# A change to a kernel

A Trainium2 kernel in Tile. Each change is traced through the code before it is run; then its result is given, and at the end why.

## The inputs

From the reference program:

~~~python
kernel_name = 'mk_recurrent_d1_jaxref_r4_dee1c3'
_drawn_inputs = setup_inputs
def setup_inputs(seed: int=0):
    np.random.seed(seed)
    _w = jnp.asarray
    def _L0_attn_setup():
        import jax, jax.numpy as jnp
        import numpy as np
        B, S, H = (4, 512, 512)
        key = jax.random.key(seed)
        k1, k2, k3 = jax.random.split(key, 3)
        xav_qkv = float(np.sqrt(6.0 / (H + 3 * H)))
        xav_out = float(np.sqrt(6.0 / (H + H)))
        return {'hidden_states': jax.random.normal(k1, (B, S, H), dtype=jnp.float32), 'w_qkv': jax.random.uniform(k2, (3 * H, H), minval=-xav_qkv, maxval=xav_qkv, dtype=jnp.float32), 'b_qkv': jnp.zeros((3 * H,), dtype=jnp.float32), 'w_out': jax.random.uniform(k3, (H, H), minval=-xav_out, maxval=xav_out, dtype=jnp.float32), 'b_out': jnp.zeros((H,), dtype=jnp.float32)}
    _L0_attn_in = _L0_attn_setup()
    def _L0_ffn_setup():
        import jax, jax.numpy as jnp
        import numpy as np
        TOP_K = 2
        EPS = 1e-06
        key = jax.random.key(seed)
        ks = jax.random.split(key, 5)
        B, S, D, E = (4, 512, 512, 8)
        sd = 1.0 / np.sqrt(D)
        return {'x': jax.random.normal(ks[0], (B, S, D), jnp.float32), 'router_w': jax.random.normal(ks[1], (D, E), jnp.float32) * sd, 'router_b': jnp.zeros((E,), jnp.float32), 'expert_w': jax.random.normal(ks[2], (E, D, D), jnp.float32) * sd, 'expert_b': jnp.zeros((E, D), jnp.float32), 'proj_w': jax.random.normal(ks[3], (D, D), jnp.float32) * sd, 'proj_b': jnp.zeros((D,), jnp.float32), 'norm_w': jnp.ones((D,), jnp.float32)}
    _L0_ffn_in = _L0_ffn_setup()
    _d = {'L0_attn_hidden_states': _L0_attn_in['hidden_states'], 'L0_attn_w_qkv': _L0_attn_in['w_qkv'], 'L0_attn_b_qkv': _L0_attn_in['b_qkv'], 'L0_attn_w_out': _L0_attn_in['w_out'], 'L0_attn_b_out': _L0_attn_in['b_out'], 'L0_ffn_router_w': _L0_ffn_in['router_w'], 'L0_ffn_router_b': _L0_ffn_in['router_b'], 'L0_ffn_expert_w': _L0_ffn_in['expert_w'], 'L0_ffn_expert_b': _L0_ffn_in['expert_b'], 'L0_ffn_proj_w': _L0_ffn_in['proj_w'], 'L0_ffn_proj_b': _L0_ffn_in['proj_b'], 'L0_ffn_norm_w': _L0_ffn_in['norm_w']}
    _x0 = _d['L0_attn_hidden_states']
    _d['L0_attn_hidden_states'] = jax.random.normal(jax.random.fold_in(jax.random.key(seed), 1), (2, 1024, 512), dtype=_x0.dtype)
    del _x0
    return _d
def setup_inputs(seed=0):
    import zlib
    import numpy as np
    out = dict(_drawn_inputs(seed))
    spreads = {'L0_attn_b_qkv': (0.0, 0.1),
     'L0_attn_b_out': (0.0, 0.1),
     'L0_ffn_router_b': (0.0, 0.446),
     'L0_ffn_expert_b': (0.0, 0.8),
     'L0_ffn_proj_b': (0.0, 0.387),
     'L0_ffn_norm_w': (1.0, 0.2)}
    factors = {}
    for name, (base, spread) in spreads.items():
        noise = np.random.default_rng([zlib.crc32(name.encode()), seed]).standard_normal(out[name].shape)
        drawn = base * np.exp(spread * noise) if base else spread * noise
        out[name] = jnp.asarray(drawn.astype(out[name].dtype))
    for name, factor in factors.items():
        out[name] = (out[name] * factor).astype(out[name].dtype)
    return out
~~~

## The kernel

This version passes the check below.

~~~python
import math
from contextlib import ExitStack
import concourse.bass as bass
import concourse.tile as tile
from concourse import mybir
from concourse.bass import ds, ts
from concourse.masks import make_identity
from concourse._compat import with_exitstack
FP = mybir.dt.float32
BF = mybir.dt.bfloat16
I32 = mybir.dt.int32
AF = mybir.ActivationFunctionType
ALU = mybir.AluOpType
AX = mybir.AxisListType
ENG = mybir.EngineType
PSUM = bass.MemoryType.PSUM
DRAM = bass.MemoryType.DRAM
P = 128
LN_EPS = 1e-5
RMS_EPS = 1e-6
LOWEST = -3.0e38
@with_exitstack
def kernel_body(
    ctx: ExitStack,
    tc: tile.TileContext,
    hidden: bass.AP,
    w_qkvT: bass.AP,
    b_qkv: bass.AP,
    w_outT: bass.AP,
    b_out: bass.AP,
    router_w: bass.AP,
    router_b: bass.AP,
    expert_w: bass.AP,
    expert_b: bass.AP,
    proj_w: bass.AP,
    proj_b: bass.AP,
    norm_w: bass.AP,
    out: bass.AP,
):
    nc = tc.nc
    B, S, H = hidden.shape
    E = router_w.shape[1]
    KC = H // P
    NTOK = B * S
    NT = NTOK // P
    ST = S // P
    G = 4
    SH = S // 512
    NS = 2 * NT + E - 1
    NSP = NS + 1
    scale = 1.0 / math.sqrt(H)
    x_d = hidden.rearrange("b (t p) h -> p (b t) h", p=P)
    out_d = out.rearrange("b (t p) h -> p (b t) h", p=P)
    const = ctx.enter_context(tc.tile_pool(name="const", bufs=1))
    keep = ctx.enter_context(tc.tile_pool(name="keep", bufs=1))
    dram = ctx.enter_context(tc.tile_pool(name="dram", bufs=1, space=DRAM))
    ps_mm = ctx.enter_context(tc.tile_pool(name="ps_mm", bufs=4, space=PSUM))
    def pool(name, bufs=1, side="left", **where):
        guard = tc.tile_pool(name=name, bufs=bufs, side=side, reuse_waits="tile", **where)
        return guard, guard.__enter__()
    ps_guard, ps_big = pool("ps_big", bufs=2, space=PSUM)
    def close(guard):
        guard.__exit__(None, None, None)
    free = set()
    def traced():
        return nc.cur_bb.bb.instructions
    def keep_order():
        last = {}
        for ins in traced():
            if ins.name in free:
                continue
            if ins.engine in last:
                tc.add_manual_dep(
                    ins,
                    last[ins.engine],
                    mybir.DependencyInfo(
                        mybir.DependencyClass.NoSync, mybir.DependencyReason.DATA
                    ),
                    reason="written order",
                )
            last[ins.engine] = ins.name
    pe, dve, act, gps, sp = nc.tensor, nc.vector, nc.scalar, nc.gpsimd, nc.sync
    QP = P // 4
    def put(d, rows):
        sp.dma_start(d.rearrange("q p f -> p q f"), rows.rearrange("p (q f) -> p q f", q=4))
    def take(z, d):
        sp.dma_start(z.rearrange("p i f -> p (i f)"), d.rearrange("q (a i) f -> (q a) (i f)", i=4))
    def turn(dst, z, order="(a i)"):
        dve.transpose(
            dst.rearrange(f"p j {order} -> p i j a", a=QP),
            z.rearrange("p i (j b) -> p i j b", b=QP),
        )
    def spread(eng, z, rows):
        for q in range(4):
            eng.dma_start(
                z[ts(q, QP)], rows[:, ts(q, P)].rearrange("(i a) f -> a i f", a=QP)
            )
    def turn_w(dst, z):
        for r in range(KC):
            dve.transpose(
                dst[:, :, ts(r, P)].rearrange("p j (i a) -> p i j a", a=QP),
                z[:, ts(r, 4), :].rearrange("p i (j b) -> p i j b", b=QP),
            )
    def in_turn(a):
        return a.rearrange("p (q j b) -> p j q b", q=4, b=QP)
    def own(a):
        return a.rearrange("p (j q b) -> p j q b", q=4, b=QP)
    xnT = [keep.tile([P, KC, S], FP, tag=f"xnT{b}", name=f"xnT{b}") for b in range(B)]
    vo = [keep.tile([P, ST, H], FP, tag=f"vo{b}", name=f"vo{b}") for b in range(B)]
    wqk = keep.tile([P, KC, H], FP, name="wqk")
    PW = 2 * P
    NPB = ST // 2
    qT = keep.tile([P, NPB, KC, PW], FP, name="qT")
    wqkT = qT.rearrange("p k c f -> p (k c f)").rearrange("p (n f) -> p n f", f=H)
    xn_d = dram.tile([NTOK, H], FP, name="xn_d")
    ho_d = dram.tile([NS * P, H], FP, name="ho_d")
    raw_guard, raw = pool("raw", side="right")
    ln_guard, ln = pool("ln")
    E1 = E + 1
    HH = H // 2
    rwvo = ln.tile([P, KC, H + E1], FP, name="rwvo")
    rw = rwvo[:, :, HH : HH + E1]
    halves = ((0, HH), (HH + E1, HH))
    x = {}
    def load_x(t):
        x[t] = ln.tile([P, H], FP, tag="x", name=f"x{t}", bufs=8)
        sp.dma_start(x[t], x_d[:, t, :])
    wv_in = raw.tile([P, KC, H], FP, name="wv_in")
    wZ = [raw.tile([P, H // QP, P], FP, tag=f"wZ{i}", name=f"wZ{i}") for i in range(2)]
    wo = raw.tile([P, KC, H], FP, name="wo")
    bqkv = const.tile([P, 3, KC], FP, name="bqkv")
    bqk = const.tile([P, 2, KC], FP, name="bqk")
    def load_wv(c):
        sp.dma_start(wv_in[:, c, :], w_qkvT[ts(c, P), ts(2, H)])
    def load_wo(n):
        sp.dma_start(
            wo[:, :, ts(n, HH)], w_outT[:, ts(n, HH)].rearrange("(c p) h -> p c h", p=P)
        )
    act.dma_start(bqkv, b_qkv.rearrange("p (i c) -> p i c", i=3))
    act.dma_start(rw[:, :, 0:E], router_w.rearrange("(c p) e -> p c e", p=P))
    load_wv(0)
    load_wo(0)
    for c in range(1, KC):
        load_wv(c)
    for t in range(2):
        load_x(t)
    load_wo(1)
    spread(sp, wZ[0], w_qkvT[:, ts(0, H)])
    for t in range(2, 8):
        load_x(t)
    ident = const.tile([P, P], FP, name="ident")
    make_identity(nc, ident)
    for q in range(4):
        for j in range(KC):
            gps.tensor_copy(bqk[ts(q, QP), :, j], bqkv[ts(j, QP), 0:2, q])
    ln_eps = const.tile([P, 1], FP, name="ln_eps")
    gps.memset(ln_eps, LN_EPS)
    rms_eps = const.tile([P, 1], FP, name="rms_eps")
    gps.memset(rms_eps, RMS_EPS)
    order = const.tile([P, E], FP, name="order")
    for e in range(E):
        gps.memset(order[:, e : e + 1], float(E - e))
    ones = const.tile([P, P], FP, name="ones")
    gps.memset(ones, 1.0)
    rb = const.tile([P, E1], FP, name="rb")
    gps.dma_start(rb[:, 0:E], router_b.partition_broadcast(P))
    bo = const.tile([P, H], FP, name="bo")
    mv = const.tile([P, NT, 2], FP, name="mv")
    std = const.tile([P, NT], FP, name="std")
    rstd = const.tile([P, NT], FP, name="rstd")
    shift = const.tile([P, NT], FP, name="shift")
    lg1 = const.tile([P, NT, E1], FP, name="lg1")
    lg = lg1[:, :, 0:E]
    ssq = const.tile([P, NT], FP, name="ssq")
    rms = const.tile([P, NT], FP, name="rms")
    rrms = const.tile([P, NT], FP, name="rrms")
    u = const.tile([P, KC], FP, name="u")
    csc = const.tile([P, NT], FP, name="csc")
    wp = const.tile([P, 2, 2, NT], FP, name="wp")
    wgt, pos = wp[:, 0], wp[:, 1]
    tok = const.tile([P, NSP], I32, name="tok")
    wgt_m = const.tile([P, 2, NT], FP, name="wgt_m")
    posi_m = const.tile([P, 2, NT], I32, name="posi_m")
    esl = const.tile([P, NSP], I32, name="esl")
    upper = const.tile([P, P], FP, name="upper")
    gps.memset(upper, 1.0)
    gps.affine_select(
        out=upper, in_=upper, pattern=[[1, P]], base=0, channel_multiplier=-1,
        compare_op=ALU.is_gt, fill=0.0,
    )
    iota = const.tile([P, P], FP, name="iota")
    gps.iota(
        iota, [[1, P]], base=0, channel_multiplier=0, allow_small_or_imprecise_dtypes=True
    )
    mixed = const.tile([P, QP, 4], FP, name="mixed")
    gps.iota(
        mixed, [[1, QP], [QP, 4]], base=0, channel_multiplier=0,
        allow_small_or_imprecise_dtypes=True,
    )
    number = const.tile([P, 1], FP, name="number")
    gps.iota(
        number, [[0, 1]], base=0, channel_multiplier=1, allow_small_or_imprecise_dtypes=True
    )
    mix = const.tile([P, P], FP, name="mix")
    gps.tensor_scalar(mix, mixed.rearrange("p a i -> p (a i)"), number, None, ALU.is_equal)
    tpart = const.tile([P, 2, NT, 2], FP, name="tpart")
    gps.iota(
        tpart[:, :, :, 0], [[0, 2], [1, NT]], base=0, channel_multiplier=0,
        allow_small_or_imprecise_dtypes=True,
    )
    gps.iota(
        tpart[:, :, :, 1], [[0, 2], [0, NT]], base=0, channel_multiplier=1,
        allow_small_or_imprecise_dtypes=True,
    )
    carry = const.tile([P, E, NT], FP, name="carry")
    gps.memset(carry, 1.0)
    gps.memset(carry[:, :, 0:1], 0.0)
    def weighted(w_, bias, name):
        s_ = raw.tile([P, H], FP, tag="s", name=name, bufs=3)
        for c in range(KC):
            b_ = bias[:, c : c + 1]
            if c:
                dve.scalar_tensor_tensor(s_, w_[:, c, :], b_, s_, ALU.mult, ALU.add)
            else:
                dve.tensor_scalar(s_, w_[:, c, :], b_, None, ALU.mult)
        return s_
    def columns(s_, name):
        ps = ps_mm.tile([P, 512], FP, tag="mm", name=name)
        for c in range(KC):
            pe.matmul(
                ps[:, c : c + 1], lhsT=s_[:, ts(c, P)], rhs=ones[:, 0:1], start=True, stop=True
            )
        return ps[:, 0:KC]
    DIRECT = 4
    def norm(g):
        gs = ts(g, 2)
        two = (2 * g, 2 * g + 1)
        for t in two:
            st = ln.tile([P, 6], FP, tag="bnst", name=f"bnst{t}", bufs=4)
            dve.bn_stats(st, x[t])
            dve.bn_aggr(mv[:, t, :], st)
        act.activation(
            std[:, gs], mv[:, gs, 1:2].rearrange("p t o -> p (t o)"), AF.Sqrt, bias=ln_eps
        )
        dve.reciprocal(rstd[:, gs], std[:, gs])
        dve.scalar_tensor_tensor(
            shift[:, gs], mv[:, gs, 0:1].rearrange("p t o -> p (t o)"), -1.0, rstd[:, gs],
            ALU.mult, ALU.mult,
        )
        for t in two:
            scaled = dict(bias=shift[:, t : t + 1], scale=rstd[:, t : t + 1])
            if t < DIRECT:
                xw[t] = raw.tile([P, H], FP, tag="xw", name=f"xw{t}", bufs=DIRECT)
                act.activation(xw[t], x[t], AF.Identity, **scaled)
            xn_[t] = ln.tile([P, H], FP, tag="xn", name=f"xn{t}", bufs=5)
            act.activation(in_turn(xn_[t]), own(x[t]), AF.Identity, **scaled)
        if two[0] >= DIRECT:
            for t in two:
                xs[t] = dram.tile([4, P, P], FP, tag="xn_s", name=f"xn_s{t}", bufs=6)
                put(xs[t], xn_[t])
        for t in two:
            if t + 8 < NT:
                load_x(t + 8)
        for t in two:
            sp.dma_start(xn_d[ts(t, P), :], xn_[t])
        if two[0] >= DIRECT:
            for t in two:
                xz[t] = ln.tile([P, 4, P], FP, tag="xz", name=f"xz{t}", bufs=6)
                take(xz[t], xs.pop(t))
    xs, xz, xn_, xw = {}, {}, {}, {}
    def turn_x(t):
        dst = xnT[t // ST][:, :, ts(t % ST, P)]
        if t >= DIRECT:
            turn(dst, xz.pop(t))
            return
        ps = ps_mm.tile([P, 512], FP, tag="mm", name=f"xt{t}").rearrange(
            "p (j f) -> p j f", j=KC
        )
        for j in range(KC):
            pe.transpose(ps[:, j, :], xw[t][:, ts(j, P)], ident)
        dve.tensor_copy(dst, ps)
    wvT = {}
    def turn_wv(c):
        ps = ps_mm.tile([P, 512], FP, tag="mm", name=f"wvt{c}").rearrange(
            "p (o f) -> p o f", o=KC
        )
        for oc in range(KC):
            pe.transpose(ps[:, oc, :], wv_in[:, c, ts(oc, P)], ident)
        wvT[c] = raw.tile([P, KC, P], FP, name=f"wvT{c}")
        dve.tensor_copy(wvT[c], ps)
    def product_vo(n, hc):
        at_, size = halves[n]
        ps = ps_mm.tile([P, 512], FP, tag="mm", name=f"pvo{hc}_{n}")
        for c in range(KC):
            pe.matmul(
                ps[:, :size],
                lhsT=wvT[hc][:, c, :],
                rhs=wo[:, c, ts(n, HH)],
                start=(c == 0),
                stop=(c == KC - 1),
            )
        act.copy(rwvo[:, hc, at_ : at_ + size], ps[:, :size])
    turn_wv(0)
    turn_wv(1)
    for hc in range(KC):
        product_vo(0, hc)
        if hc + 2 < KC:
            turn_wv(hc + 2)
        if hc == 2:
            norm(0)
    turn_w(wqkT[:, 0:KC], wZ[0])
    product_vo(1, 0)
    norm(1)
    bb = raw.tile([P, KC], FP, name="bb")
    dve.tensor_tensor(bb, bqkv[:, 0, :], bqkv[:, 1, :], ALU.mult)
    product_vo(1, 1)
    sq_ = weighted(wqkT[:, 0:KC], bqk[:, 1], "sq")
    product_vo(1, 2)
    norm(2)
    product_vo(1, 3)
    pbb = ps_mm.tile([P, 512], FP, tag="mm", name="pbb")
    pe.matmul(pbb[:, 0:KC], lhsT=ones, rhs=bb, start=True, stop=True)
    dve.tensor_reduce(rb[:, E:E1], pbb[:, 0:KC], AX.X, ALU.add)
    turn_x(0)
    turn_x(1)
    dve.tensor_copy(rw[:, :, E], columns(sq_, "pw"))
    for t in range(NT):
        if t % 2 == 0 and t + 6 < NT:
            norm(t // 2 + 3)
        if t + 2 < NT:
            turn_x(t + 2)
        pv = ps_big.tile([P, 2, 512], FP, tag="big", name=f"pv{t}")
        for n, cols in enumerate((ds(0, HH + E1), ds(HH + E1, HH))):
            for c in range(KC):
                pe.matmul(
                    pv[:, n, : HH + E1 * (1 - n)],
                    lhsT=xnT[t // ST][:, c, ts(t % ST, P)],
                    rhs=rwvo[:, c, cols],
                    start=(c == 0),
                    stop=(c == KC - 1),
                )
        dst = vo[t // ST][:, t % ST, :].rearrange("p (n f) -> p n f", n=2)
        act.copy(dst, pv[:, :, 0:HH])
        dve.tensor_tensor(lg1[:, t, :], pv[:, 0, HH : HH + E1], rb, ALU.add)
        if t == 1:
            spread(sp, wZ[1], w_qkvT[:, ts(1, H)])
        if t == 2:
            gps.dma_start(bo, b_out.partition_broadcast(P))
        if t == 4:
            turn_w(wqkT[:, KC:], wZ[1])
        if t == 6:
            sk_ = weighted(wqkT[:, KC:], bqk[:, 0], "sk")
        if t == 8:
            vb = weighted(wo, bqkv[:, 2], "vb")
        if t == 9:
            dve.tensor_copy(u, columns(sk_, "pu"))
        if t == 11:
            pvb = ps_mm.tile([P, 512], FP, tag="mm", name="pvb")
            pe.matmul(pvb, lhsT=ones, rhs=vb, start=True, stop=True)
            dve.tensor_tensor(bo, pvb, bo, ALU.add)
            close(raw_guard)
            ew_guard, ewp = pool("ew", side="right")
            ew = ewp.tile([P, E, KC, H], FP, name="ew")
        if t == 12:
            for e in range(E):
                sp.dma_start(ew[:, e], expert_w[e].rearrange("(c p) f -> p c f", p=P))
    close(ln_guard)
    eb_guard, ebp = pool("eb", side="right")
    eb = ebp.tile([P, E, H], FP, name="eb")
    sp.dma_start(eb, expert_b.partition_broadcast(P))
    def queries(oc):
        ps = ps_big.tile([P, SH, 512], FP, tag="big", name=f"pq{oc}")
        for half in range(SH):
            for c in range(KC):
                pe.matmul(
                    ps[:, half, :],
                    lhsT=wqk[:, c, ts(oc, P)],
                    rhs=xnT[0][:, c, ts(half, 512)],
                    start=(c == 0),
                    stop=(c == KC - 1),
                )
        act.activation(
            qT[:, :, oc, :],
            ps.rearrange("p a (k f) -> p (a k) f", f=PW),
            AF.Identity,
            bias=u[:, oc : oc + 1],
        )
    def queries_of(k, bank):
        for oc in range(KC):
            ps = bank(f"pr{k}_{oc}")
            for c in range(KC):
                pe.matmul(
                    ps[:, :PW],
                    lhsT=wqk[:, c, ts(oc, P)],
                    rhs=xnT[1][:, c, ts(k, PW)],
                    start=(c == 0),
                    stop=(c == KC - 1),
                )
            act.activation(qT[:, k, oc, :], ps[:, :PW], AF.Identity, bias=u[:, oc : oc + 1])
    def product(hc):
        ps = ps_mm.tile([P, 512], FP, tag="mm", name=f"pqk{hc}")
        for c in range(KC):
            pe.matmul(
                ps,
                lhsT=wqkT[:, c, ts(hc, P)],
                rhs=wqkT[:, KC + c, :],
                start=(c == 0),
                stop=(c == KC - 1),
            )
        act.copy(wqk[:, hc, :], ps)
    rt_guard, rt = pool("rt")
    def bc(a):
        return a.unsqueeze(2).to_broadcast([P, NT, E])
    hot = rt.tile([P, 2, NT, E], FP, name="hot")
    def first_max(src, n):
        m = rt.tile([P, NT], FP, name=f"m{n}")
        dve.tensor_reduce(m, src, AX.X, ALU.max)
        key = rt.tile([P, NT, E], FP, name=f"key{n}")
        dve.tensor_tensor(key, src, bc(m), ALU.is_equal)
        dve.tensor_tensor(
            key, key, order.unsqueeze(1).to_broadcast([P, NT, E]), ALU.mult
        )
        km = rt.tile([P, NT], FP, name=f"km{n}")
        dve.tensor_reduce(km, key, AX.X, ALU.max)
        dve.tensor_tensor(hot[:, n], key, bc(km), ALU.is_equal)
        return m
    m1 = first_max(lg, 0)
    rest = rt.tile([P, NT, E], FP, name="rest")
    dve.scalar_tensor_tensor(rest, hot[:, 0], LOWEST, lg, ALU.mult, ALU.add)
    m2 = first_max(rest, 1)
    ex = rt.tile([P, NT], FP, name="ex")
    dve.tensor_tensor(ex, m2, m1, ALU.subtract)
    act.activation(ex, ex, AF.Exp)
    both = rt.tile([P, E, NT], FP, name="both")
    dve.tensor_tensor(both.rearrange("p e t -> p t e"), hot[:, 0], hot[:, 1], ALU.add)
    upto = rt.tile([P, E, NT], FP, name="upto")
    def flat(a):
        return a.rearrange("p a b -> p (a b)")
    dve.tensor_tensor_scan(flat(upto), flat(carry), flat(both), 0.0, ALU.mult, ALU.add)
    before = rt.tile([P, E, NT], FP, name="before")
    dve.tensor_tensor(before, upto, both, ALU.subtract)
    product(0)
    product(1)
    pk = ps_mm.tile([P, 512], FP, tag="mm", name="pk")
    pe.matmul(pk[:, 0:E], lhsT=ones, rhs=upto[:, :, NT - 1], start=True, stop=True)
    pr_ = ps_mm.tile([P, 512], FP, tag="mm", name="prank")
    pe.matmul(pr_[:, : E * NT], lhsT=upper, rhs=flat(both), start=True, stop=False)
    pe.matmul(pr_[:, : E * NT], lhsT=ones, rhs=flat(before), start=False, stop=True)
    cnt = rt.tile([P, E], I32, name="cnt")
    dve.tensor_scalar(cnt, pk[:, 0:E], float(P - 1), None, ALU.add)
    dve.tensor_scalar(cnt, cnt, 7, None, ALU.logical_shift_right)
    nsl = rt.tile([P, E], FP, name="nsl")
    dve.tensor_copy(nsl, cnt)
    end = rt.tile([P, E], FP, name="end")
    dve.tensor_tensor_scan(end, ones[:, 0:E], nsl, 0.0, ALU.mult, ALU.add)
    first = rt.tile([P, E], FP, name="first")
    dve.tensor_tensor(first, end, nsl, ALU.subtract)
    dve.tensor_scalar(first, first, float(P), None, ALU.mult)
    row = rt.tile([P, E, NT], FP, name="row")
    dve.tensor_tensor(
        row,
        pr_[:, : E * NT].rearrange("p (e t) -> p e t", e=E),
        first.unsqueeze(2).to_broadcast([P, E, NT]),
        ALU.add,
    )
    for n in range(2):
        dve.tensor_tensor(
            hot[:, n], hot[:, n], row.rearrange("p e t -> p t e"), ALU.mult
        )
    dve.tensor_reduce(pos, hot, AX.X, ALU.add)
    loi = rt.tile([P, 2, NT], I32, name="loi")
    dve.tensor_copy(loi, pos)
    dve.tensor_scalar(loi, loi, P - 1, None, ALU.bitwise_and)
    lo = rt.tile([P, 2, NT], FP, name="lo")
    dve.tensor_copy(lo, loi)
    hi = rt.tile([P, 2, NT], FP, name="hi")
    dve.tensor_tensor(hi, pos, lo, ALU.subtract)
    dve.tensor_scalar(hi, hi, 1.0 / P, None, ALU.mult)
    tsel = rt.tile([P, 2 * NT, 2, NSP], BF, name="tsel")
    hsel = rt.tile([P, 2 * NT, NSP], BF, name="hsel")
    dve.tensor_tensor(
        hsel,
        iota[:, 0:NSP].unsqueeze(1).to_broadcast([P, 2 * NT, NSP]),
        flat(hi).unsqueeze(2).to_broadcast([P, 2 * NT, NSP]),
        ALU.is_equal,
    )
    tp = tpart.rearrange("p n t k -> p (n t) k")
    for k in range(2):
        dve.tensor_tensor(
            tsel[:, :, k, :],
            hsel,
            tp[:, :, k].unsqueeze(2).to_broadcast([P, 2 * NT, NSP]),
            ALU.mult,
        )
    product(2)
    product(3)
    queries(0)
    pt_ = ps_mm.tile([P, 512], FP, tag="mm", name="ptok")
    LG = 8
    for g in range(2 * NT // LG):
        lsel = rt.tile([P, LG, P], BF, tag="lsel", name=f"lsel{g}", bufs=4)
        dve.tensor_tensor(
            lsel,
            mixed.rearrange("p a i -> p (a i)").unsqueeze(1).to_broadcast([P, LG, P]),
            flat(lo)[:, ts(g, LG)].unsqueeze(2).to_broadcast([P, LG, P]),
            ALU.is_equal,
        )
        for j in range(LG):
            i = g * LG + j
            pe.matmul(
                pt_[:, : 2 * NSP],
                lhsT=lsel[:, j, :],
                rhs=tsel[:, i].rearrange("p k s -> p (k s)"),
                start=(i == 0),
                stop=(i == 2 * NT - 1),
            )
    tk = rt.tile([P, 2, NSP], FP, name="tk")
    dve.tensor_copy(tk.rearrange("p k s -> p (k s)"), pt_[:, : 2 * NSP])
    dve.scalar_tensor_tensor(
        tok, tk[:, 0, :], float(P), tk[:, 1, :], ALU.mult, ALU.add
    )
    past = rt.tile([P, NSP, E], FP, name="past")
    dve.tensor_tensor(
        past,
        iota[:, 0:NSP].unsqueeze(2).to_broadcast([P, NSP, E]),
        end.unsqueeze(1).to_broadcast([P, NSP, E]),
        ALU.is_ge,
    )
    npast = rt.tile([P, NSP], FP, name="npast")
    dve.tensor_reduce(npast, past, AX.X, ALU.add)
    dve.tensor_scalar(esl, npast, float(E - 1), None, ALU.min)
    den2 = rt.tile([P, NT], FP, name="den2")
    dve.tensor_scalar(den2, ex, 1.0, None, ALU.add)
    dve.reciprocal(wgt[:, 0], den2)
    dve.tensor_tensor(wgt[:, 1], ex, wgt[:, 0], ALU.mult)
    dve.tensor_scalar(csc, lg1[:, :, E], scale, None, ALU.mult)
    close(rt_guard)
    queries(1)
    pm = ps_mm.tile([P, 512], FP, tag="mm", name="pm")
    pe.matmul(
        pm[:, : 4 * NT], lhsT=mix, rhs=wp.rearrange("p k n t -> p (k n t)"), start=True, stop=True
    )
    pm_ = pm[:, : 4 * NT].rearrange("p (k n t) -> p k n t", k=2, n=2)
    dve.tensor_copy(wgt_m, pm_[:, 0])
    dve.tensor_copy(posi_m, pm_[:, 1])
    for oc in range(2, KC):
        queries(oc)
    pw_guard, pwp = pool("pw")
    pw = pwp.tile([P, KC, H], FP, name="pw")
    mo_guard, mo = pool("mo", bufs=3)
    LR = 8
    regs, xg, xs, sz, gT = {}, {}, {}, {}, {}
    def expert_of(s):
        if s % LR == 0:
            n = min(LR, NS - s)
            was = len(traced())
            _, got = nc.values_load_multi_w_load_instructions(
                esl[0:1, s : s + n],
                engines=(ENG.PE, ENG.DVE),
                min_val=0,
                max_val=E - 1,
                skip_runtime_bounds_check_because="a count of comparisons, held below E",
            )
            regs.update({s + i: r for i, r in enumerate(got)})
            free.update(ins.name for ins in traced()[was:])
        return regs.pop(s)
    def gather(s):
        xg[s] = mo.tile([P, H], FP, tag="xg", name=f"xg{s}")
        gps.indirect_dma_start(
            out=xg[s],
            out_offset=None,
            in_=xn_d,
            in_offset=bass.IndirectOffsetOnAxis(ap=tok[:, s : s + 1], axis=0),
        )
    def put_s(s):
        xs[s] = dram.tile([4, P, P], FP, tag="xs", name=f"xs{s}", bufs=4)
        put(xs[s], xg.pop(s))
    def take_s(s):
        sz[s] = mo.tile([P, 4, P], FP, tag="sz", name=f"sz{s}")
        take(sz[s], xs.pop(s))
    def turn_s(s):
        gT[s] = mo.tile([P, KC, P], FP, tag="gT", name=f"gT{s}", bufs=2)
        turn(gT[s], sz.pop(s), "(i a)")
    def expert(s):
        r = expert_of(s)
        ph = ps_mm.tile([P, 512], FP, tag="mm", name=f"ph{s}")
        g_ = gT.pop(s)
        for c in range(KC):
            pe.matmul(
                ph,
                lhsT=g_[:, c, :],
                rhs=ew[:, ds(r, 1), c, :].rearrange("p e f -> p (e f)"),
                start=(c == 0),
                stop=(c == KC - 1),
            )
        h = mo.tile([P, H], FP, tag="h", name=f"h{s}")
        dve.tensor_tensor(
            h, ph, eb[:, ds(r, 1), :].rearrange("p e f -> p (e f)"), ALU.add
        )
        act.activation(h, h, AF.Silu)
        act.dma_start(ho_d[ts(s, P), :], h)
    steps = ((gather, 4), (put_s, 3), (take_s, 2), (turn_s, 1), (expert, 0))
    def pipeline(steps, i, n):
        for step, lead in steps:
            if 0 <= i + lead < n:
                step(i + lead)
    for s in range(-steps[0][1], NS):
        pipeline(steps, s, NS)
        if s == LR:
            for q in range(4):
                sp.dma_start(
                    pw[ts(q, QP)], proj_w[ts(q, P), :].rearrange("(j b) f -> b j f", b=QP)
                )
    close(mo_guard)
    close(eb_guard)
    close(ew_guard)
    KH = KC // 2
    NP = NT // 2
    at_guard, at = pool("at", bufs=2)
    cm_guard, cm = pool("cm", bufs=2)
    pb = cm.tile([P, H], FP, name="pb", bufs=1)
    nw = cm.tile([P, H], FP, name="nw", bufs=1)
    hg, cs, cz, ct, xr, y = {}, {}, {}, {}, {}, {}
    ps_, pz, pT, den, rden, base = {}, {}, {}, {}, {}, {}
    sw, tw = {}, {}
    def left(k):
        a_ = qT[:, k % NPB]
        return [a_[:, ds(h * KH, KH), ts(i, P)] for i in range(2) for h in range(2)]
    def right(b):
        return [xnT[b][:, ds(h * KH, KH), ts(n, 512)] for h in range(2) for n in range(2)]
    def sum_left(k):
        a11, a12, a21, a22 = left(k)
        w_ = at.tile([P, 3, KH, P], FP, tag="sw", name=f"sw{k}")
        s2, s3, s4 = (w_[:, i] for i in range(3))
        gps.tensor_tensor(s3, a11, a21, ALU.subtract)
        gps.tensor_tensor(a21, a21, a22, ALU.add)
        gps.tensor_tensor(s2, a21, a11, ALU.subtract)
        gps.tensor_tensor(s4, a12, s2, ALU.subtract)
        sw[k] = a21, s2, s3, s4
    def sum_right(b):
        b11, b12, b21, b22 = right(b)
        w_ = at.tile([P, 3, KH, 512], FP, tag="tw", name=f"tw{b}", bufs=1)
        t2, t3, t4 = (w_[:, i] for i in range(3))
        dve.tensor_tensor(t3, b22, b12, ALU.subtract)
        dve.tensor_tensor(b12, b12, b11, ALU.subtract)
        dve.tensor_tensor(t2, b22, b12, ALU.subtract)
        dve.tensor_tensor(t4, b21, t2, ALU.subtract)
        tw[b] = b12, t2, t3, t4
    def fetch(t):
        hg[t] = []
        for n in range(2):
            g_ = cm.tile([P, H], FP, tag=f"hg{n}", name=f"hg{n}_{t}")
            gps.indirect_dma_start(
                out=g_,
                out_offset=None,
                in_=ho_d,
                in_offset=bass.IndirectOffsetOnAxis(ap=posi_m[:, n, t : t + 1], axis=0),
            )
            hg[t].append(g_)
    def combine(t):
        a_, b_ = hg.pop(t)
        act.activation(a_, a_, AF.Copy, scale=wgt_m[:, 0, t : t + 1])
        cb = cm.tile([P, H], FP, tag="cb", name=f"cb{t}")
        dve.scalar_tensor_tensor(cb, b_, wgt_m[:, 1, t : t + 1], a_, ALU.mult, ALU.add)
        cs[t] = dram.tile([4, P, P], FP, tag="cs", name=f"cs{t}", bufs=4)
        put(cs[t], cb)
    def take_c(t):
        cz[t] = cm.tile([P, 4, P], FP, tag="cz", name=f"cz{t}")
        take(cz[t], cs.pop(t))
    def fetch_x(t):
        xr[t] = cm.tile([P, H], FP, tag="xr", name=f"xr{t}")
        sp.dma_start(xr[t], xn_d[ts(t, P), :])
    def turn_c(t):
        ct[t] = cm.tile([P, KC, P], FP, tag="ct", name=f"ct{t}")
        turn(ct[t], cz.pop(t), "(i a)")
    def add_b(t):
        gps.tensor_tensor(in_turn(xr[t]), in_turn(xr[t]), own(pb), ALU.add)
    def project(t):
        po = ps_mm.tile([P, 512], FP, tag="mm", name=f"po{t}")
        c_ = ct.pop(t)
        for c in range(KC):
            pe.matmul(
                po, lhsT=c_[:, c, :], rhs=pw[:, c, :], start=(c == 0), stop=(c == KC - 1)
            )
        y[t] = cm.tile([P, H], FP, tag="y", name=f"y{t}", bufs=4)
        dve.tensor_tensor(own(y[t]), own(po), in_turn(xr.pop(t)), ALU.add)
        act.activation(po, y[t], AF.Square, accum_out=ssq[:, t : t + 1])
    def gates(ts_):
        g_ = ds(ts_[0], len(ts_))
        act.activation(rms[:, g_], ssq[:, g_], AF.Sqrt, bias=rms_eps, scale=1.0 / H)
        dve.reciprocal(rrms[:, g_], rms[:, g_])
        for t in ts_:
            base[t] = cm.tile([P, H], FP, tag="base", name=f"base{t}", bufs=4)
            sp.dma_start(base[t], x_d[:, t, :])
            dve.scalar_tensor_tensor(y[t], y[t], rrms[:, t : t + 1], nw, ALU.mult, ALU.mult)
            act.activation(y[t], y[t], AF.Silu)
            bg = cm.tile([P, H], FP, tag="bg", name=f"bg{t}", bufs=1)
            gps.tensor_tensor(bg, bo, y[t], ALU.mult)
            gps.tensor_tensor(base[t], base[t], bg, ALU.add)
    def softmax(t, sc):
        nm = at.tile([P, 1], FP, tag="nm", name=f"nm{t}")
        dve.tensor_reduce(nm, sc, AX.X, ALU.max)
        ct_ = csc[:, t : t + 1]
        dve.tensor_scalar(nm, nm, -scale, ct_, ALU.mult, ALU.subtract)
        dve.tensor_tensor(nm, nm, ct_, ALU.add)
        pr = at.tile([P, S], FP, tag="pr", name=f"pr{t}")
        den[t] = at.tile([P, 1], FP, tag="den", name=f"den{t}", bufs=4)
        act.activation(in_turn(pr), own(sc), AF.Exp, bias=nm, scale=scale, accum_out=den[t])
        ps_[t] = dram.tile([4, P, 2 * P], FP, tag="ps", name=f"ps{t}", bufs=4)
        put(ps_[t], pr)
    def inverse(t):
        rden[t] = at.tile([P, 1], FP, tag="rden", name=f"rden{t}", bufs=4)
        dve.reciprocal(rden[t], den.pop(t))
    def scores(t):
        sc = ps_big.tile([P, SH, 512], FP, tag="big", name=f"sc{t}")
        for half in range(SH):
            for c in range(KC):
                pe.matmul(
                    sc[:, half, :],
                    lhsT=qT[:, t // 2 % NPB, c, ts(t % 2, P)],
                    rhs=xnT[t // ST][:, c, ts(half, 512)],
                    start=(c == 0),
                    stop=(c == KC - 1),
                )
        softmax(t, sc.rearrange("p a f -> p (a f)"))
    def pair_scores(k):
        a11, a12, a21, a22 = left(k)
        b11, b12, b21, b22 = right(k // NPB)
        (s1, s2, s3, s4), (t1, t2, t3, t4) = sw.pop(k), tw[k // NPB]
        sc = at.tile([P, 2, 2, 512], FP, tag="sc", name=f"sc{k}", bufs=1)
        c11, c12, c21, c22 = (sc[:, i, n] for i in range(2) for n in range(2))
        def times(l_, r_):
            ps = ps_s.tile([P, 512], FP, tag="s", name=f"pp{k}")
            for c in range(KH):
                pe.matmul(
                    ps, lhsT=l_[:, c, :], rhs=r_[:, c, :], start=(c == 0), stop=(c == KH - 1)
                )
            return ps
        def plus(dst, ps, other):
            dve.tensor_tensor(dst, ps, other, ALU.add)
        act.copy(c11, times(a11, b11))
        yield
        plus(c12, times(s2, t2), c11)
        yield
        plus(c21, times(s3, t3), c12)
        yield
        p5 = times(s1, t1)
        plus(c22, p5, c21)
        plus(c12, p5, c12)
        yield
        plus(c21, times(a22, t4), c21)
        yield
        p3 = times(s4, b22)
        softmax(2 * k + 1, sc[:, 1].rearrange("p n f -> p (n f)"))
        plus(c12, p3, c12)
        yield
        plus(c11, times(a12, b21), c11)
        softmax(2 * k, sc[:, 0].rearrange("p n f -> p (n f)"))
        yield
    def take_p(t):
        pz[t] = at.tile([P, 4, 2 * P], FP, tag="pz", name=f"pz{t}")
        take(pz[t], ps_.pop(t))
    def turn_p(t):
        pT[t] = at.tile([P, ST, P], FP, tag="pT", name=f"pT{t}")
        turn(pT[t], pz.pop(t))
    def attend(t, widths):
        b, qt = divmod(t, ST)
        p_, g_, x_, r_ = pT.pop(t), y.pop(t), base.pop(t), rden.pop(t)
        o = at.tile([P, H], FP, tag="o", name=f"o{t}")
        at_ = 0
        for w_ in widths:
            cols = ds(at_, w_)
            po = ps_mm.tile([P, 512], FP, tag="mm", name=f"so{t}_{at_}")
            for kt in range(ST):
                pe.matmul(
                    po[:, :w_],
                    lhsT=p_[:, kt, :],
                    rhs=vo[b][:, kt, cols],
                    start=(kt == 0),
                    stop=(kt == ST - 1),
                )
            o_ = o[:, cols]
            dve.scalar_tensor_tensor(o_, po[:, :w_], r_, g_[:, cols], ALU.mult, ALU.mult)
            dve.tensor_tensor(o_, o_, x_[:, cols], ALU.add)
            sp.dma_start(out_d[:, t, cols], o_)
            at_ += w_
    def both_of(step, k):
        if k < NP:
            for t in (2 * k, 2 * k + 1):
                step(t)
    both_of(fetch, 0)
    sum_left(1)
    scores(0)
    both_of(combine, 0)
    both_of(fetch, 1)
    take_p(0)
    scores(1)
    close(ps_guard)
    ps_guard, ps_s = pool("ps_s", bufs=4, space=PSUM)
    both_of(take_c, 0)
    both_of(fetch_x, 0)
    sp.dma_start(pb, proj_b.partition_broadcast(P))
    take_p(1)
    sp.dma_start(nw, norm_w.partition_broadcast(P))
    sum_right(0)
    both_of(inverse, 0)
    queries_of(0, lambda name: ps_mm.tile([P, 512], FP, tag="mm", name=name))
    for k in range(NP):
        more = k + 1 < NP
        if more:
            n = pair_scores(k + 1)
            if k:
                both_of(turn_c, k + 1)
                both_of(add_b, k + 1)
                if k + 2 < NP:
                    sum_left(k + 2)
            next(n)
            next(n)
            if k == 0:
                both_of(combine, 1)
                both_of(take_c, 1)
            next(n)
            turn_p(2 * k)
            next(n)
            if k == 0:
                both_of(turn_c, 0)
                both_of(add_b, 0)
            next(n)
            turn_p(2 * k + 1)
            next(n)
            next(n)
            if k == 0:
                both_of(turn_c, 1)
                sum_left(2)
                both_of(fetch, 2)
            if k + 1 < NPB:
                queries_of(k + 1, lambda name: ps_s.tile([P, 512], FP, tag="s", name=name))
            both_of(combine, k + 2)
            if k == 0:
                both_of(project, 0)
                both_of(fetch_x, 1)
                both_of(add_b, 1)
            both_of(project, k + 1)
            both_of(fetch, k + 3)
            both_of(inverse, k + 1)
            both_of(take_p, k + 1)
            gates(range(0, 4) if k == 0 else (2 * k + 2, 2 * k + 3))
            both_of(take_c, k + 2)
            both_of(fetch_x, k + 2)
            if k + 2 == NPB:
                sum_right(1)
        else:
            turn_p(2 * k + 1)
        attend(2 * k, (H,))
        if k + 2 == NP:
            turn_p(2 * k + 2)
        attend(2 * k + 1, (H,) if more else (HH, P, P))
    for guard in (cm_guard, at_guard, pw_guard, ps_guard):
        close(guard)
    keep_order()
_INS = [
    "L0_attn_hidden_states",
    "L0_attn_w_qkv",
    "L0_attn_b_qkv",
    "L0_attn_w_out",
    "L0_attn_b_out",
    "L0_ffn_router_w",
    "L0_ffn_router_b",
    "L0_ffn_expert_w",
    "L0_ffn_expert_b",
    "L0_ffn_proj_w",
    "L0_ffn_proj_b",
    "L0_ffn_norm_w",
]
def kernel(**inputs):
    import numpy as _np
    import concourse.bacc as _bacc
    import concourse.tile as _tile
    from concourse import mybir as _mybir
    from concourse.bass_utils import run_bass_kernel_spmd as _run
    laid = {n: _np.asarray(inputs[n]) for n in _INS}
    laid["L0_attn_w_qkv"] = laid["L0_attn_w_qkv"].T
    laid["L0_attn_w_out"] = laid["L0_attn_w_out"].T
    laid["L0_attn_b_qkv"] = laid["L0_attn_b_qkv"].reshape(-1, 128).T
    nc = _bacc.Bacc("TRN2", target_bir_lowering=False, num_devices=1)
    arrays, args = {}, []
    for name in _INS:
        a = _np.ascontiguousarray(laid[name])
        arrays[f"in_{name}_dram"] = a
        args.append(
            nc.dram_tensor(
                f"in_{name}_dram", a.shape, _mybir.dt.from_np(a.dtype), kind="ExternalInput"
            ).ap()
        )
    shape = inputs["L0_attn_hidden_states"].shape
    args.append(
        nc.dram_tensor(
            "out_0_dram", shape, _mybir.dt.from_np(_np.dtype("float32")), kind="ExternalOutput"
        ).ap()
    )
    with _tile.TileContext(nc) as tc:
        kernel_body(tc, *args)
    r = _run(nc, [arrays], core_ids=[0])
    return r.results[0]["out_0_dram"]
~~~

## The check

Each version is built for the chip and then run in the instruction-level simulator with its race detector on. The run must end, and the outputs must be finite and agree with the reference within bounds. A version can fail by a data race, a semaphore race, a deadlock, NaN or inf, wrong values, a read of memory that it has not written, or a refusal by the build. The simulator fills memory that was never written with NaN and refuses most reads of bytes that still belong to an earlier tile. Tile gives a tile its slot at its first write; tiles of one tag take their slots in the order in which the code first writes them, while other ready work may be reordered; a deadlock over slots is found when the kernel is built. The race detector takes semaphore waits and drains, with what follows from them, as order. Queue order serves between TensorE's matmuls and transposes, except in the row-tile case below; on another engine it does not order a compute instruction's write after an earlier compute instruction's read, whatever the distance. It also counts as data races, when nothing orders them, two engines on one PSUM bank and 32-partition quadrant, reads included; two matmuls from different row tiles of one tiling mode into one bank and quadrant; and two Pool instructions in which different Q7 cores both read or both write the same 16 partitions, the cores being counted from each operand's start partition. A wait on an engine's compute instruction covers its earlier compute instructions. Most reads of SBUF or PSUM bytes last written under another tensor's name are refused, padding included.

## Change 1, to the kernel above

~~~diff
--- before.py
+++ after.py
@@ -181,7 +181,7 @@
     tok = const.tile([P, NSP], I32, name="tok")
     wgt_m = const.tile([P, 2, NT], FP, name="wgt_m")
     posi_m = const.tile([P, 2, NT], I32, name="posi_m")
-    esl = const.tile([P, NSP], I32, name="esl")
+    esl = const.tile([P, 2, NSP], I32, name="esl")
     upper = const.tile([P, P], FP, name="upper")
     gps.memset(upper, 1.0)
     gps.affine_select(
@@ -528,7 +528,8 @@
     )
     npast = rt.tile([P, NSP], FP, name="npast")
     dve.tensor_reduce(npast, past, AX.X, ALU.add)
-    dve.tensor_scalar(esl, npast, float(E - 1), None, ALU.min)
+    dve.tensor_scalar(esl[:, 0], npast, float(E - 1), None, ALU.min)
+    dve.tensor_copy(esl[:, 1], npast)
     den2 = rt.tile([P, NT], FP, name="den2")
     dve.tensor_scalar(den2, ex, 1.0, None, ALU.add)
     dve.reciprocal(wgt[:, 0], den2)
@@ -549,20 +550,24 @@
     pw = pwp.tile([P, KC, H], FP, name="pw")
     mo_guard, mo = pool("mo", bufs=3)
     LR = 8
+    SURE = NS - E + 1
     regs, xg, xs, sz, gT = {}, {}, {}, {}, {}
+    def load(s, n, row, engines, largest):
+        was = len(traced())
+        _, got = nc.values_load_multi_w_load_instructions(
+            esl[0:1, row, s : s + n],
+            engines=engines,
+            min_val=0,
+            max_val=largest,
+            skip_runtime_bounds_check_because="a count of comparisons of E experts",
+        )
+        free.update(ins.name for ins in traced()[was:])
+        return got
     def expert_of(s):
         if s % LR == 0:
             n = min(LR, NS - s)
-            was = len(traced())
-            _, got = nc.values_load_multi_w_load_instructions(
-                esl[0:1, s : s + n],
-                engines=(ENG.PE, ENG.DVE),
-                min_val=0,
-                max_val=E - 1,
-                skip_runtime_bounds_check_because="a count of comparisons, held below E",
-            )
-            regs.update({s + i: r for i, r in enumerate(got)})
-            free.update(ins.name for ins in traced()[was:])
+            for i, r in enumerate(load(s, n, 0, (ENG.PE, ENG.DVE), E - 1)):
+                regs[s + i] = r
         return regs.pop(s)
     def gather(s):
         xg[s] = mo.tile([P, H], FP, tag="xg", name=f"xg{s}")
@@ -585,14 +590,32 @@
         r = expert_of(s)
         ph = ps_mm.tile([P, 512], FP, tag="mm", name=f"ph{s}")
         g_ = gT.pop(s)
-        for c in range(KC):
-            pe.matmul(
-                ph,
-                lhsT=g_[:, c, :],
-                rhs=ew[:, ds(r, 1), c, :].rearrange("p e f -> p (e f)"),
-                start=(c == 0),
-                stop=(c == KC - 1),
-            )
+        def product():
+            for c in range(KC):
+                pe.matmul(
+                    ph,
+                    lhsT=g_[:, c, :],
+                    rhs=ew[:, ds(r, 1), c, :].rearrange("p e f -> p (e f)"),
+                    start=(c == 0),
+                    stop=(c == KC - 1),
+                )
+        if s < SURE:
+            product()
+        else:
+            (e_,) = load(s, 1, 1, (ENG.PE,), E)
+            keep_order()
+            with tc.If(e_ < E) as used:
+                product()
+            with used.Else():
+                any_ = ident.bitcast(BF)
+                for half in range(2):
+                    pe.matmul(
+                        ph[:, ts(half, 256)],
+                        lhsT=any_[:, 0:P],
+                        rhs=any_,
+                        start=True,
+                        stop=True,
+                    )
         h = mo.tile([P, H], FP, tag="h", name=f"h{s}")
         dve.tensor_tensor(
             h, ph, eb[:, ds(r, 1), :].rearrange("p e f -> p (e f)"), ALU.add
~~~

### Trace

1. Hunks in order.
   - `esl` grows from `[P, NSP]` to `[P, 2, NSP]` I32 in `const`.
   - The DVE write of `esl` becomes a write of `esl[:, 0]` plus a new `dve.tensor_copy(esl[:, 1], npast)`.
   - `SURE = NS - E + 1` is added, and the register load becomes `load(s, n, row, engines, largest)`.
   - `expert_of` calls `load` on row 0 for PE and DVE.
   - `expert` keeps its four matmuls for `s < SURE`. Otherwise it loads row 1 on PE, calls `keep_order()`, and puts the matmuls in `tc.If(e_ < E)`, with two bf16 matmuls of `ident` in the `Else`. Both branches write `ph`, tag `mm`.

2. Sizes. B=2, S=1024, H=512, E=8, so NT=16, NS=39, NSP=40 and SURE=32. `esl` goes from 160 to 320 bytes per partition.

3. Does the growth still fit? With entries padded to 32 bytes, `const` adds up to 8352 bytes with the new `esl`. `keep` is xnT 32768 + vo 32768 + wqk 8192 + qT 16384 = 90112. The tight moment is t=11, with `ln` and `ew` both open. `ln` holds rwvo 8352, x 16384, xn 10240, xz 12288 and bnst 128, which is 47392; `ew` is 65536. The total is 211392 against about 208 KiB, so about 1,400 bytes remain. In the expert phase: 98464 + 65536 + eb 16384 + pw 8192 + mo 22528 = 211104. Both fit.

4. Who writes row 1 before PE loads it? `npast` is produced by `tensor_reduce`, then `dve.tensor_copy(esl[:, 1], npast)` writes all 40 columns as I32 from exact small integers. `npast` lives in `rt`, and the copy stands before `close(rt_guard)`. The read `esl[0:1, 1, s:s+1]` has shape [1, 1]. Tile tracks the read-after-write dependence by tile access, across engines. The row is written under its own name, so the load finds valid bytes.

5. Is `s < 32` always a used slot? Each of 2048 tokens takes two experts, so the counts sum to 4096 rows. The slots used are the sum of the rounded-up counts over 128, at least 32 and at most 39. `past` counts `end[e] <= s`. At s=31, `end[7] >= 32`, so the count is at most 7. At s=38 with 36 slots used, all eight ends are at most 38, the count is 8, and `e_ < E` is false. The bound `largest=E` admits 8. With 39 used, s=38 gives at most 7 and the real product runs. A used slot therefore always takes the true branch.

6. Which registers index memory? `r` comes from row 0, held at 7, so `ew[:, ds(r, 1)]` and `eb[:, ds(r, 1)]` stay within eight experts. `e_` is only compared. At s=32, `expert_of` loads n=min(8, 7)=7 values for 32 to 38; `s + n` is 39, inside the row. These values live across the later branches, but the printed lines never rewrite them.

7. Is the `Else` operand legal? `ident` is fp32 [128, 128]; as BF it is [128, 256]. `lhsT` is [128, 128], `rhs` is [128, 256], and the output is 256 fp32 columns of one bank. 1.0 splits into halves 0x0000 and 0x3F80, both finite. Both operands are bf16, both in SBUF from partition 0, and the output is fp32 PSUM, as TensorE requires.

8. Does the second `start=True` damage the first half? By the Trainium skill's PSUM page, `first_mm` clears written-bits over the bank and leaves the data. Columns 0–255 keep their values, nothing accumulates later, and the two matmuls cover all 512 columns. DVE then reads a fully written `ph`.

9. Can junk in an unused slot reach an output? `h` becomes small finite numbers plus `eb`, then Silu, then rows of `ho_d` from s*128. `fetch` reads rows `posi_m`, which come from `pos`; every such row is below `end[7] * 128`. No token fetches an unused slot. All of `ho_d` is still written.

10. Does skipping `gT` break a release or a wait? `turn_s` writes `gT[s]` either way; only the If branch reads it. Its slot is released after its accessors, and gT[s+2] is first written two trips on, past the If. For `ph`, both branches hold PE writes, and the earlier occupant of the `mm` slot was read by DVE. The first write in each branch needs that read finished. Tile makes the semaphores and supports `If` with `Else`; how it equalises four matmuls against two at the join is not in the printed lines, and nothing there shows it failing.

11. Are the branches well formed? Only PE instructions sit inside, and `e_` is loaded for PE only, so the comparing engine is the one that branches. `used.Else()` directly follows the If. The nested `product` shadows the outer one only inside `expert`; outer uses, `product(0)` to `product(3)`, ran earlier.

12. Does calling `keep_order()` early make a cycle? It chains each engine's instructions in `traced()` in written order, excluding names in `free`. `load` adds the row 1 load to `free` first. Each edge goes to an earlier written instruction, so repeats over one block, or a fresh block after an If, both stay acyclic. The final call covers what remains in the current block.

13. Could a block boundary deadlock a slot? At s=32, written order is gather(36), put_s(35), take_s(34), turn_s(33), expert(32). xg[36] takes the slot of xg[33], read by put_s(33) two trips earlier. sz[34] takes that of sz[31], read by turn_s(31) at s=30. gT[33] takes that of gT[31], read by expert(31). h[32] takes that of h[29], whose store is earlier. At s=38 only expert(38) remains. Every release a block needs is written before it.

14. Neighbours. The new DVE copy reads `npast` beside another reader and writes a distinct row, so no overwrite hazard appears. The DVE add after the join reads `ph` and waits for PE, so a PSUM bank conflict would need that wait missing.

15. Weighing. No certain fault was found. The riskiest access is the DVE read of `ph` after a two-way write, together with slot reuse in whichever branch runs; Tile's dependence tracking through If/Else closes it, and the `Else` covers all 512 columns. The residual risk is how the builder treats blocks and semaphores at the joins. The forecast is a pass.

Verdict before the run: it passes the check (chance of passing: 71 in 100).

### Result

The version passed the check.

## Why change 1 passed

A near version read memory that it had not written, or went out of bounds:

~~~text
RuntimeError: Attempt to read data for psum tensor ph32_1668 (id: 81) accessed memory that's potentially conflicting with
  - ph28_1576 (line 586, id: 77)
~~~

From that version to this one:

~~~diff
--- before.py
+++ after.py
@@ -182,5 +182,5 @@
     wgt_m = const.tile([P, 2, NT], FP, name="wgt_m")
     posi_m = const.tile([P, 2, NT], I32, name="posi_m")
-    esl = const.tile([P, NSP], I32, name="esl")
+    esl = const.tile([P, 2, NSP], I32, name="esl")
     upper = const.tile([P, P], FP, name="upper")
     gps.memset(upper, 1.0)
@@ -529,5 +529,6 @@
     npast = rt.tile([P, NSP], FP, name="npast")
     dve.tensor_reduce(npast, past, AX.X, ALU.add)
-    dve.tensor_scalar(esl, npast, float(E - 1), None, ALU.min)
+    dve.tensor_scalar(esl[:, 0], npast, float(E - 1), None, ALU.min)
+    dve.tensor_copy(esl[:, 1], npast)
     den2 = rt.tile([P, NT], FP, name="den2")
     dve.tensor_scalar(den2, ex, 1.0, None, ALU.add)
@@ -550,18 +551,22 @@
     mo_guard, mo = pool("mo", bufs=3)
     LR = 8
+    SURE = NS - E + 1
     regs, xg, xs, sz, gT = {}, {}, {}, {}, {}
+    def load(s, n, row, engines, largest):
+        was = len(traced())
+        _, got = nc.values_load_multi_w_load_instructions(
+            esl[0:1, row, s : s + n],
+            engines=engines,
+            min_val=0,
+            max_val=largest,
+            skip_runtime_bounds_check_because="a count of comparisons of E experts",
+        )
+        free.update(ins.name for ins in traced()[was:])
+        return got
     def expert_of(s):
         if s % LR == 0:
             n = min(LR, NS - s)
-            was = len(traced())
-            _, got = nc.values_load_multi_w_load_instructions(
-                esl[0:1, s : s + n],
-                engines=(ENG.PE, ENG.DVE),
-                min_val=0,
-                max_val=E - 1,
-                skip_runtime_bounds_check_because="a count of comparisons, held below E",
-            )
-            regs.update({s + i: r for i, r in enumerate(got)})
-            free.update(ins.name for ins in traced()[was:])
+            for i, r in enumerate(load(s, n, 0, (ENG.PE, ENG.DVE), E - 1)):
+                regs[s + i] = r
         return regs.pop(s)
     def gather(s):
@@ -586,18 +591,30 @@
         ph = ps_mm.tile([P, 512], FP, tag="mm", name=f"ph{s}")
         g_ = gT.pop(s)
-        def mm():
-          for c in range(KC):
-            pe.matmul(
-                ph,
-                lhsT=g_[:, c, :],
-                rhs=ew[:, ds(r, 1), c, :].rearrange("p e f -> p (e f)"),
-                start=(c == 0),
-                stop=(c == KC - 1),
-            )
-        if s >= 2 * NT:
-            with tc.If(r < 5):
-                mm()
+        def product():
+            for c in range(KC):
+                pe.matmul(
+                    ph,
+                    lhsT=g_[:, c, :],
+                    rhs=ew[:, ds(r, 1), c, :].rearrange("p e f -> p (e f)"),
+                    start=(c == 0),
+                    stop=(c == KC - 1),
+                )
+        if s < SURE:
+            product()
         else:
-            mm()
+            (e_,) = load(s, 1, 1, (ENG.PE,), E)
+            keep_order()
+            with tc.If(e_ < E) as used:
+                product()
+            with used.Else():
+                any_ = ident.bitcast(BF)
+                for half in range(2):
+                    pe.matmul(
+                        ph[:, ts(half, 256)],
+                        lhsT=any_[:, 0:P],
+                        rhs=any_,
+                        start=True,
+                        stop=True,
+                    )
         h = mo.tile([P, H], FP, tag="h", name=f"h{s}")
         dve.tensor_tensor(
~~~

The easiest break is a path on which `ph` is read without being written. `dve.tensor_tensor(h, ph, ...)` runs for every slot, whichever way the branch goes.

The near version shows it. `with tc.If(r < 5): mm()` had no other branch, and `r` came from the clamped row, at most 7. At s=32, the first slot with `s >= 2 * NT`, the matmuls were evidently skipped. Tag `mm` has 4 buffers, so `ph32` took the slot of `ph28`, and the message names exactly that pair. The rule, a refused read of bytes last written under another name, is stated in the check.

Here `used.Else()` runs two matmuls over `ph[:, ts(half, 256)]`, which cover all 512 columns with finite data from `ident`. The second `start=True` clears written-bits, not data, by the Trainium skill's PSUM page.

The condition is sound too. Row 1 is the unclamped copy of `npast`, so `e_` is 8 only past the last used slot. Used slots number 32 to 39, hence `SURE` = 32. A skipped slot's rows of `ho_d` are named by no `pos`. The near condition could also skip used slots of experts 5 to 7.

On a chip. No chip run of this version is shown, and a pass in the simulator leaves that open.

The trace in hindsight. Steps 5, 7, 8 and 9 decided it: the branch is false only for unused slots, the other branch writes all of `ph`, and no token fetches the result. The space sums of step 3 recount to 211392 and 211104 bytes.

Counted from the If of slot s, step 10 is false in "gT[s+2] is first written two trips on": `turn_s` has lead 1, so it is written one trip on, at trip s+1. That is still past the If of slot s, so its conclusion holds.

Step 10 left the builder's handling of unequal branches open, and step 11 rested on a guess about which engine branches. The pass settles both for the simulator run only.

To carry over. When a producer of a tile is put under a runtime branch while its reader stays outside, check that the other path writes every byte the reader takes, and that the condition skips only results nobody uses.
